# A change to a kernel

A Trainium2 kernel in raw Bass. Each change is traced through the code before it is run; then its result is given, and at the end why.

## The inputs

From the reference program:

~~~python
kernel_name = 'mk_decoder_preln_d1_seqx_r8_6795c0'
~~~

The reference program's inputs, by name, type and shape:

~~~text
x: float32 [128, 64, 128]
ctx_1024: float32 [128, 64, 128]
mask_BxS2_if1: int32 [128, 64]
L0_attn_Wq: float32 [128, 128]
L0_attn_Wk: float32 [128, 128]
L0_attn_Wv: float32 [128, 128]
L0_attn_Wo: float32 [128, 128]
L0_ffn_ln_scale: float32 [128]
L0_ffn_ln_bias: float32 [128]
L0_ffn_gate_w: float32 [8, 128]
L0_ffn_Wg: float32 [8, 128, 256]
L0_ffn_Wu: float32 [8, 128, 256]
L0_ffn_Wd: float32 [8, 256, 128]
L0_ffn_sWg: float32 [128, 256]
L0_ffn_sWu: float32 [128, 256]
L0_ffn_sWd: float32 [256, 128]
~~~

## The kernel

This version passes the check below. Parts that the changes do not touch are left out, as marked.

~~~python
import numpy as np
import concourse.bass as bass
from concourse import mybir
from contextlib import ExitStack
F32 = mybir.dt.float32
BF16 = mybir.dt.bfloat16
I32 = mybir.dt.int32
ALU = mybir.AluOpType
ACT = mybir.ActivationFunctionType
AX = mybir.AxisListType.X
P = 128
SEQS, T, D = 128, 64, 128
TOKENS = SEQS * T
H, DH = 16, 8
HALF = DH // 2
TILES = TOKENS // P
GT = 4
GROUPS = TILES // GT
GS = GT * P // T
GN = GT * P
R, C = 8, 2
# ... lines 22 to 24 left out
E, INTER, TOP = 8, 256, 2
CH = INTER // P
LN_EPS, DEN_EPS, TOP_EPS = 1e-5, 1e-6, 1e-5
SCALE = DH ** -0.5
MASKED = -1e9 / SCALE
REGION = TOKENS + P
TILE_MAX = (TOP * TOKENS + E * (P - 1)) // P
# ... lines 32 to 44 stand in the diff
CONST_AT = dict(zip(CONST, np.cumsum([0, *CONST.values()])[:-1].tolist()))
CONST_N = sum(CONST.values())
def shape_constants():
# ... lines 48 to 51 left out
    part("ident")[:] = np.eye(P)
# ... lines 53 to 67 left out
def on(g):
    return not isinstance(g, int) or 0 <= g < GROUPS
def since(g, first):
    return not isinstance(g, int) or g >= first
def decoder_block(nc, x, ctx, mask, wq, wk, wv, wo, ln_scale, ln_bias, gate_w, wg, wu, wd, swg, swu, swd,
                  consts, out):
    routed = nc.dram_tensor("routed", [E * REGION + SPARE * P, ROW], F32, kind="Internal").ap()
    mixed = nc.dram_tensor("mixed", [TOP * TOKENS, D], F32, kind="Internal").ap()
    with ExitStack() as stack:
        def sb(name, shape, dt=F32):
            return stack.enter_context(nc.sbuf_tensor(name, shape, dt))
        banks = [stack.enter_context(nc.psum_tensor(f"bank{n}", [P, 512], F32)) for n in range(8)]
        A_S, A_O, FRONT0, B_S, B_T, B_O, FRONT1 = 0, 1, 2, (3, 4), 5, 6, 7
        F_UP, F_HT, F_X, F_O = (0, 1, 2), (3, 4, 5), 6, 7
        X = sb("X", [P, TILES, D])
        xfT = sb("xfT", [P, TOKENS])
        con = sb("con", [P, CONST_N])
# ... lines 85 to 91 stand in the diff
        ones_row = sb("ones_row", [1, P], BF16)
# ... lines 93 to 98 stand in the diff
            const(n) for n in ("ident", "causal", "cos", "sin", "row", "half", "order"))
        a_stat = sb("a_stat", [P, GT, 6])
        a_mv = sb("a_mv", [P, GT, 2])
        a_rs = sb("a_rs", [P, GT])
        a_xn = sb("a_xn", [P, GT, D])
        a_xnT = sb("a_xnT", [P, GN])
        qk = sb("qk", [P, GT * 2 * D])
        rot = sb("rot", [P, GT * 2 * D])
        phi = sb("phi", [P, GT * 2 * D])
        qT = sb("qT", [P, 2, GN])
# ... lines 109 to 120 left out
        b_xn = sb("b_xn", [P, GT, D])
        ctxP = sb("ctxP", [P, GT, D])
        ctxD = sb("ctxD", [P, GS, D])
        maskB = sb("maskB", [P, GN], I32)
        ctxT = sb("ctxT", [P, 2, GN])
        bias_row = sb("bias_row", [1, 2, GN], BF16)
# ... lines 127 to 132 left out
        b_rec = sb("b_rec", [P, 2, R * C])
        b_y = sb("b_y", [P, 2, D])
# ... lines 135 to 142 stand in the diff
        c_p = sb("c_p", [P, GT, E])
        c_t = sb("c_t", [P, GT, E])
        c_pick = sb("c_pick", [P, TOP, GT, E])
        c_sel = sb("c_sel", [P, GT, E], BF16)
        c_m = sb("c_m", [P, GT])
        c_best = sb("c_best", [P, TOP, GT])
        c_pos = sb("c_pos", [P, GT, E])
        c_hit = sb("c_hit", [P, TOP, GT, E])
        c_at = sb("c_at", [P, GT, TOP])
        c_idx = sb("c_idx", [P, 2, GT, TOP], I32)
# ... lines 153 to 159 stand in the diff
        t_sq = sb("t_sq", [1, E, E])
        t_end = sb("t_end", [1, E])
# ... lines 162 to 170 left out
        s_h = Vblk[:, :, :, :, :, :].rearrange("p m b r c e -> p (m b r c e)")[:, 0:2 * CH * GN]\
            .rearrange("p (m c n) -> p m c n", m=2, c=CH)
        f_x = sb("f_x", [P, UNROLL, ROW])
        f_xT = sb("f_xT", [P, 3, P])
        f_sg, f_h, f_hT = (room[:, n * 3 * INTER:(n + 1) * 3 * INTER].rearrange("p (m i) -> p m i", i=INTER)
                           for room, n in ((qk[:, :], 0), (rot[:, :], 0), (Am[:, :, :].rearrange("p m n -> p (m n)"), 0)))
        f_y = sb("f_y", [P, UNROLL, D])
        y_in = Cblk[:, :, :, :, :, :, :].rearrange("p m b r c q e -> p (m b r c q e)")
        y_in2 = Kblk[:, :, :, :].rearrange("p m r n -> p (m r n)")
        names = """w_in x_in0 x_in1 con_in s_in ffw_in set_z set_ps set_cp set_ps2 set_d
            a_st a_ag a_ve a_rsd a_xnd a_xnT_ps a_xnTd a_qk_ps a_qkd a_v_ps a_vd a_r2 a_r1 a_rt a_mn a_ex a_ph
# ... lines 182 to 192 stand in the diff
        f_in = [S[f"f_in{u}"] for u in range(UNROLL)]
        f_out = [S[f"f_out{u}"] for u in range(UNROLL)]
# ... lines 195 to 200 left out
        mixed_v = mixed.rearrange("(o t p) d -> o p t d", o=TOP, p=P)
# ... lines 202 to 224 left out
        def routed_slots(eng, slot):
            for u in range(UNROLL):
                slot(0, u)
# ... lines 228 to 240 stand in the diff
            for n, w in enumerate((wq, wk, wv, wo)):
                sp.dma_start(a_xn[:, n, :], w).then_inc(S["w_in"], 16)
# ... lines 243 to 247 left out
            def load_ctx(j):
# ... lines 249 to 252 left out
                sp.dma_start(maskB[:, :], mask[bass.ds(j * GS, GS), :].rearrange("b k -> (b k)")
                             .rearrange("(o n) -> o n", o=1).to_broadcast([P, GN])).then_inc(S["b_in"], 16)
# ... lines 255 to 258 left out
            sp.wait_ge(S["set_z"], 1)
# ... lines 260 to 278 left out
            for e in range(E):
                at = sp.value_load(t_pad[0:1, e:e + 1], min_val=e * REGION, max_val=e * REGION + TOKENS)
                sp.dma_start(routed[bass.ds(at, P), :], pad[:, :]).then_inc(S["t_padded"], 16)
            sp.wait_ge(S["t_padded"], 16 * E)
            sp.wait_ge(S["t_spare"], 16)
            for m in range(2):
                sp.wait_ge(c_sc[m], 16 * GT * TOP * (GROUPS // 2))
            def load_tile(t, u):
                at = sp.value_load(t_row[0:1, bass.ds(t * UNROLL + u, 1)], min_val=0,
# ... lines 288 to 290 left out
                sp.dma_start(f_x[:, u, :], routed[bass.ds(at, P), :]).then_inc(f_in[u], 16)
# ... lines 292 to 296 left out
            for u in range(UNROLL):
                sp.wait_ge(f_out[u], 16 * TURNS)
            def load_mixed(i, u):
                sp.dma_start(y_in[:, u * GN:(u + 1) * GN].rearrange("p (t d) -> p t d", t=GT),
                             mixed_v[0][:, group(i), :]).then_inc(y_ld[u], 16)
                sp.dma_start(y_in2[:, u * GN:(u + 1) * GN].rearrange("p (t d) -> p t d", t=GT),
# ... lines 303 to 310 left out
        def _(pe):
            pe.wait_ge(S["con_in"], 16)
            pe.wait_ge(S["w_in"], 7 * 16)
            for n in range(4):
                pe.transpose(banks[0][:, n * D:(n + 1) * D], a_xn[:, n, :], ident)
# ... lines 316 to 324 stand in the diff
                if on(d):
                    pe.wait_ge(S["c_lg"], d + 1)
                elif since(f, 1):
                    pe.wait_ge(S["a_kcd"], C * f)
                for t in range(GT):
                    ins = pe.transpose(banks[FRONT0][:, t * P:(t + 1) * P], a_xn[:, t, :], ident)
# ... lines 331 to 351 left out
            def a_qk_T(f, h, c):
# ... lines 353 to 361 left out
                if on(c):
                    pe.wait_ge(S["c_xfTd"], 2 * c + 2)
# ... lines 364 to 376 left out
            def a_values(a, k, par):
# ... lines 378 to 385 left out
                for r in range(R):
                    at = t % 2 * H * E9 + r * C * E9
# ... lines 388 to 390 left out
            def a_out_T(h, f, d):
# ... lines 392 to 394 left out
                elif on(d):
                    pe.wait_ge(S["c_lg"], d + 1)
# ... lines 397 to 445 left out
            def b_values(b, k, par):
# ... lines 447 to 454 left out
                for rp in range(R // 2):
                    for c in range(C):
                        at = t % 2 * H * E9 + (rp * C + c) * 2 * E9
# ... lines 458 to 461 left out
            def c_norm_T(c, h, d, par):
                pe.wait_ge(S["c_xf"], GT * c + GT)
                if on(d):
                    pe.wait_ge(S["c_read"], d + 1)
# ... lines 466 to 469 left out
                ins.then_inc(S["c_xfT_ps"], 1)
            def c_logits(c, f):
                if on(f):
                    pe.wait_ge(S["a_kcd"], C * f + C)
                pe.wait_ge(S["c_xfTd"], 2 * c + 2)
# ... lines 475 to 477 left out
                ins.then_inc(S["c_lg_ps"], 1)
            def c_positions(d, h):
                pe.wait_ge(S["c_seld"], d + 1)
# ... lines 481 to 493 left out
                ins.then_inc(S["c_ps"], 1)
            def step(s, par):
                f, a, h, b, c, d = s + 1, s, s - 1, s - 2, s - 3, s - BEHIND
                odd = 1 - par
# ... lines 498 to 534 left out
            pe.wait_ge(S["c_xfTd"], 2 * GROUPS)
            pe.wait_ge(S["c_read"], GROUPS)
# ... lines 537 to 545 left out
            def shared_down(i, par):
# ... lines 547 to 549 left out
                for t in range(GT):
                    for c in range(CH):
                        ins = pe.matmul(banks[4 + par][:, t * D:(t + 1) * D], s_h[:, par, c, t * P:(t + 1) * P],
# ... lines 553 to 558 left out
            def tile_T(t, u):
                n = t * UNROLL + u
                pe.wait_ge(f_in[u], 16 * t + 16)
                if not is_first(t, u):
                    pe.wait_ge(S["f_xTd"], n)
                pe.transpose(banks[F_X][:, 0:P], f_x[:, u, 0:D], ident).then_inc(S["f_xT_ps"], 1)
            def tile_up(t, u):
# ... lines 566 to 579 stand in the diff
                e = pe.value_load(t_expert[0:1, bass.ds(n, 1)], min_val=0, max_val=E - 1)
                pe.wait_ge(S["f_hTd"], n + 1)
# ... lines 582 to 600 stand in the diff
            act.wait_ge(S["set_ps"], 1)
# ... lines 602 to 608 stand in the diff
            def a_norm_evac(f):
                act.wait_ge(S["a_xnT_ps"], f + 1)
                act.copy(a_xnT[:, :], banks[FRONT0][:, :]).then_inc(S["a_xnTd"], 1)
            def a_qk_evac(f):
                if since(f, 1):
                    act.wait_ge(S["a_ph"], f)
                for m, bank in enumerate((FRONT1, FRONT0)):
                    act.wait_ge(S["a_qk_ps"], 2 * f + m + 1)
                    act.copy(qk[:, m * GN:(m + 1) * GN], banks[bank][:, :]).then_inc(S["a_qkd"], 1)
            def a_v_evac(f, par):
                if since(f, 2):
                    act.wait_ge(S["a_av"], GS * (f - 1))
                act.wait_ge(S["a_v_ps"], f + 1)
                for c in range(C):
                    rows = slice(c * T, (c + 1) * T)
                    act.copy(Vblk[rows, par, :, :, c, 0:DH],
# ... lines 625 to 632 stand in the diff
                    act.wait_ge(S["a_qb"], GS * (f - 1))
                    act.wait_ge(S["a_s"], GS * (f - 1))
                act.copy(qT[:, par, :], banks[FRONT1][:, :]).then_inc(S["a_qTd"], 1)
                act.wait_ge(S["a_kT_ps"], f + 1)
                for c in range(C):
                    act.copy(Kc[c * T:(c + 1) * T, par, :, c, :], halves_of(FRONT0, c)).then_inc(S["a_kcd"], 1)
            def a_out_evac(h):
                act.wait_ge(S["a_yT_ps"], h + 1)
                act.copy(a_yT[:, :], banks[FRONT0][:, :]).then_inc(S["a_yTd"], 1)
            def b_norm_evac(h, par):
                act.wait_ge(S["b_qT_ps"], h + 1)
                if since(h, 2):
                    act.wait_ge(S["b_s"], GS * (h - 1))
                for c in range(C):
                    act.copy(Qc[c * T:(c + 1) * T, par, :, c, :], halves_of(FRONT1, c)).then_inc(S["b_qcd"], 1)
# ... lines 648 to 654 left out
            def b_probs_evac(b, k):
                act.wait_ge(S["b_eT_ps"], GS * b + k + 1)
                act.copy(ExT[:, k % 2].rearrange("p r c q -> p (r c q)"), banks[B_T][:, :]).then_inc(S["b_eTd"], 1)
            def c_norm_evac(c, par):
                act.wait_ge(S["c_xfT_ps"], c + 1)
                if since(c, 1):
                    act.wait_ge(S["c_lg_ps"], c)
                act.copy(c_xfT[:, :], banks[FRONT0][:, :]).then_inc(S["c_xfTd"], 1)
                act.copy(xfT[:, bass.ds(c * GN, GN)], banks[FRONT0][:, :]).then_inc(S["c_xfTd"], 1)
                act.copy(c_row[:, par, :, 1, 0:D], c_row[:, par, :, 0, 0:D]).then_inc(S["c_cp"], 1)
            def c_exp(c):
                act.wait_ge(S["c_lg"], c + 1)
                act.activation(c_p[:, :, :], c_p[:, :, :], ACT.Exp).then_inc(S["c_ex"], 1)
            def step(s, par):
                f, a, h, b, c, d = s + 1, s, s - 1, s - 2, s - 3, s - BEHIND
                odd = 1 - par
                for k in range(GS):
# ... lines 672 to 690 left out
                    if k == 4 and on(c):
                        c_norm_evac(c, odd)
# ... lines 693 to 695 left out
            def shared(i):
                for c in range(CH):
                    act.wait_ge(S["s_up"], i * CH + c + 1)
                    if since(i, 1):
                        act.wait_ge(S["s_hd"], (i - 1) * CH + c + 1)
                    act.activation(s_sg[:, c, :], banks[2 * c][:, :], ACT.Silu).then_inc(S["s_si"], 1)
            shared(0)
# ... lines 703 to 722 stand in the diff
                act.dma_start(tok_out[:, group(i), :], X[:, group(i), :]).then_inc(S["y_st"], 16)
        @block.gpsimd
        def _(pool):
            pool.memset(pad[:, :], 0.0).then_inc(S["set_z"], 1)
            pool.memset(rot[:, 0:P], 1.0).then_inc(S["set_z"], 1)
            pool.memset(Kc[:, :, :, :, :], 0.0).then_inc(S["set_z"], 1)
            pool.memset(Qc[:, :, :, :, :], 0.0).then_inc(S["set_z"], 1)
# ... lines 730 to 735 stand in the diff
            pool.wait_ge(S["con_in"], 16)
            for m in range(2):
# ... lines 738 to 743 left out
            ins.then_inc(S["set_z"], 1)
            def carry_wait(u):
                return pool.tensor_tensor(tick[:, u:u + 1], minus_half[:, 0:1], minus_half[:, 0:1], ALU.add)
            rows = row.rearrange("p (r o) -> p r o", o=1).to_broadcast([P, R, T])
# ... lines 748 to 753 stand in the diff
            def a_block(g, k, par):
                if k == 0:
                    pool.wait_ge(S["a_qTd"], g + 1)
                if since(g, 1) or k >= RING:
                    pool.wait_ge(S["a_s"], GS * g + k - RING + 1)
                build(Qblk, qT[:, par, :], k).then_inc(S["a_qb"], 1)
            def b_block(g, k, par):
                if k == 0:
                    pool.wait_ge(S["b_cTd"], g + 1)
                if since(g, 1) or k >= RING:
                    pool.wait_ge(S["b_s"], GS * g + k - RING + 1)
                build(Kblk, ctxT[:, par, :], k).then_inc(S["b_kb"], 1)
            def a_rope(f):
# ... lines 767 to 771 left out
                for half in range(2):
                    pool.tensor_tensor(dst[:, :, half, :], src[:, :, 1 - half, :],
                                       sin.rearrange("p (o f) -> p o f", o=1).to_broadcast([P, GT * 2 * H, HALF]),
                                       ALU.mult).then_inc(S["a_r2"], 1)
            def b_context(h, par, c):
                pool.wait_ge(S["b_in"], B_LOADS * 16 * (h + 1))
                if since(h, 2):
                    pool.wait_ge(S["b_av"], GS * (h - 1))
                src = ctxD[:, :, :].rearrange("p b (c r q e) -> p c q b r e", c=C, q=2, e=DH)
                for q in range(2):
                        mark = halves[:, q:q + 1].rearrange("p (a b o) -> p a b o", a=1, o=1)
                        pool.tensor_tensor(Cblk[:, par, :, :, c, q, 0:DH], src[:, c, q],
                                           mark.to_broadcast([P, GS, R // 2, DH]), ALU.mult).then_inc(S["b_cb"], 1)
            def c_scatter(d, par, t):
# ... lines 786 to 792 stand in the diff
                        .then_inc(c_sc[par], 16)
            def step(s, par):
                e, f, a, h, b, c, d = s + 2, s + 1, s, s - 1, s - 2, s - 3, s - BEHIND
                odd = 1 - par
                for k in range(GS):
                    if k == 3 and on(c):
                        rsqrt(c, c_rs, S["c_ve"], S["c_rsd"])
                    if k == 6 and on(h):
# ... lines 801 to 807 stand in the diff
                        a_block(g, n, odd if n < 2 else par)
                    g, n = slot_of(b, k + 2)
                    if on(g):
                        b_block(g, n, odd if n < 2 else par)
                    if k < C and on(h):
                        b_context(h, odd, k)
                    if k == 2 and on(f):
                        a_rope(f)
                    if k >= 5 and on(d):
                        c_scatter(d, par, k - 5)
# ... lines 818 to 835 stand in the diff
            dve.wait_ge(S["set_z"], 1)
            dve.memset(pad[:, D + 1:D + 2].bitcast(I32), NOWHERE).then_inc(S["set_d"], 1)
            dve.wait_ge(S["con_in"], 16)
            dve.tensor_copy(before[:, :], const("before")).then_inc(S["set_d"], 1)
            dve.tensor_copy(c_base[:, :], const("region")).then_inc(S["set_d"], 1)
            dve.tensor_copy(c_place[:, :, :].rearrange("p t n -> p (t n)"), const("place")).then_inc(S["set_d"], 1)
            dve.wait_ge(S["w_in"], 7 * 16)
            dve.wait_ge(S["set_ps"], 1)
            dve.tensor_scalar(gateT[:, :], banks[1][:, 0:E], lnp[:, 0:1], None, ALU.mult).then_inc(S["set_d"], 1)
            dve.tensor_scalar(rot[:, P:P + E], banks[1][:, 0:E], lnp[:, 1:2], None, ALU.mult).then_inc(S["set_d"], 1)
            dve.wait_ge(S["set_cp"], 3)
            def statistics(i, src, stat, mv, rs, s_st, s_ag, s_ve):
                for t in range(GT):
                    dve.bn_stats(stat[:, t, :], src(t)).then_inc(s_st, 1)
                dve.wait_ge(s_st, GT * i + GT)
                dve.memset(rs[:, :], LN_EPS)
                for t in range(GT):
                    dve.bn_aggr(mv[:, t, :], stat[:, t, :]).then_inc(s_ag, 1)
                dve.wait_ge(s_ag, GT * i + GT)
                dve.tensor_tensor(rs[:, :], rs[:, :], mv[:, :, 1], ALU.add).then_inc(s_ve, 1)
# ... lines 856 to 862 left out
            def a_statistics(f):
                dve.wait_ge(S["x_in0" if isinstance(f, int) and f == 0 else "x_in1"], 16)
                statistics(f, x_tile(f), a_stat, a_mv, a_rs, S["a_st"], S["a_ag"], S["a_ve"])
            def a_norm(f):
                if since(f, 1):
                    dve.wait_ge(S["a_xnT_ps"], f)
                normalise(f, x_tile(f), a_mv, a_rs, lambda t: a_xn[:, t, :], S["a_rsd"], S["a_xnd"])
            def a_rotate(f):
                dve.wait_ge(S["a_qkd"], 2 * f + 2)
                n = GT * 2 * H * 2
                dve.tensor_tensor(rot[:, :].rearrange("p (n f) -> p n f", f=HALF),
                                  qk[:, :].rearrange("p (n f) -> p n f", f=HALF),
                                  cos.rearrange("p (o f) -> p o f", o=1).to_broadcast([P, n, HALF]), ALU.mult)\
                    .then_inc(S["a_r1"], 1)
            def a_rotate2(f):
                dve.wait_ge(S["a_r1"], f + 1)
                dve.wait_ge(S["a_r2"], 2 * f + 2)
                for half, op in ((0, ALU.subtract), (1, ALU.add)):
# ... lines 881 to 888 stand in the diff
            def a_mask(a, k):
                dve.wait_ge(S["a_s"], GS * a + k + 1)
                dve.tensor_tensor(Am[:, k % 2, :].rearrange("p (r n) -> p r n", n=T),
                                  banks[A_S][:, :].rearrange("p (r n) -> p r n", n=T),
                                  causal.rearrange("p (o n) -> p o n", o=1).to_broadcast([P, R, T]), ALU.mult)\
                    .then_inc(S["a_am"], 1)
            def a_divide(g, m):
# ... lines 896 to 899 left out
                dve.reciprocal(a_rec[:, :, :], a_den[:, :, :]).then_inc(S["a_rc"], 1)
                dve.wait_ge(S["a_rc"], 2 * g + m + 1)
                if m == 0 and since(g, 1):
                    dve.wait_ge(S["a_yT_ps"], g)
                for t in range(2):
# ... lines 905 to 907 left out
                    dve.tensor_tensor(dst, src, rec, ALU.mult).then_inc(S["a_yd"], 1)
# ... lines 909 to 928 left out
            def b_max(b, k):
# ... lines 930 to 933 left out
                dve.tensor_scalar(shift[:, k, :], mx[:, k, :], -SCALE, None, ALU.mult).then_inc(S["b_mh"], 1)
            def b_divide(g, m):
                dve.wait_ge(S["b_av"], GS * g + (m + 1) * (GS // 2))
                num = banks[B_O][:, 0:2 * H * E9].rearrange("p (t n e) -> p t n e", t=2, e=E9)
                dve.reciprocal(b_rec[:, :, :], num[:, :, :, DH]).then_inc(S["b_rc"], 1)
                dve.wait_ge(S["b_rc"], 2 * g + m + 1)
                for t in range(2):
                    for c in range(C):
# ... lines 942 to 945 left out
                        ins = dve.tensor_tensor(dst, src, rec, ALU.mult)
# ... lines 947 to 949 left out
                dve.tensor_tensor(xs, xs, b_y[:, :, :], ALU.add).then_inc(S["b_x2"], 1)
                if m == 1:
                    dve.wait_ge(S["b_x2"], 2 * g + 2)
            def c_statistics(c):
                statistics(c, x_tile(c), c_stat, c_mv, c_rs, S["c_st"], S["c_ag"], S["c_ve"])
            def c_norm(c, par):
# ... lines 956 to 1007 stand in the diff
                dve.tensor_tensor(c_pos[:, :, :], bank[:, 0:GT * E].rearrange("p (t e) -> p t e", e=E),
                                  per_expert(c_base[:, :]), ALU.add).then_inc(S["c_posd"], 1)
                dve.wait_ge(S["c_posd"], d + 1)
                dve.tensor_tensor(c_base[:, :], c_base[:, :], bank[:, GT * E:(GT + 1) * E], ALU.add).then_inc(S["c_read"], 1)
                dve.tensor_tensor(c_hit[:, :, :, :], c_pick[:, :, :, :],
                                  c_pos[:, :, :].rearrange("p (o t) e -> p o t e", o=1).to_broadcast([P, TOP, GT, E]),
                                  ALU.mult).then_inc(S["c_hitd"], 1)
                dve.wait_ge(S["c_hitd"], d + 1)
                dve.tensor_reduce(c_at[:, :, :].rearrange("p t n -> p n t"), c_hit[:, :, :, :], AX, ALU.add)\
                    .then_inc(S["c_atd"], 1)
                dve.wait_ge(S["c_atd"], d + 1)
                dve.tensor_copy(c_idx[:, par, :, :], c_at[:, :, :]).then_inc(S["c_idxd"], 1)
            def step(s, par):
                e, f, a, h, b, c, d = s + 2, s + 1, s, s - 1, s - 2, s - 3, s - BEHIND
                odd = 1 - par
                for k in range(GS):
# ... lines 1024 to 1033 left out
                    if k % 4 == 1:
                        g, m = (b, 0) if k == 5 else (b - 1, 1)
                        if on(g):
# ... lines 1037 to 1042 stand in the diff
                        c_statistics(c)
                    if k == 3 and on(d):
                        c_index(d, par)
                    if k == 3 and on(f):
                        a_rotate2(f)
                    if k == 3 and on(c):
                        c_norm(c, odd)
# ... lines 1050 to 1052 left out
                        b_statistics(h)
                    if k == 6 and on(h):
# ... lines 1055 to 1066 stand in the diff
                links[0] += 1
                ins.then_inc(S["t_ch"], 1)
                dve.wait_ge(S["t_ch"], links[0])
            dve.wait_ge(S["c_read"], GROUPS)
# ... lines 1071 to 1074 left out
            link(dve.tensor_scalar(t_int[:, :], t_cnt[:, :], float(P - 1), None, ALU.add))
# ... lines 1076 to 1078 left out
            link(dve.tensor_tensor(t_sq[:, :, :], const("upto")[0:1, :].rearrange("p (a b) -> p a b", b=E),
                                   nt.to_broadcast([1, E, E]), ALU.mult))
# ... lines 1081 to 1087 left out
            link(dve.tensor_scalar(t_st[:, :], t_st[:, :], float(P), None, ALU.mult))
            link(dve.scalar_tensor_tensor(t_row[:, :], t_e[:, :], float(REGION), t_st[:, :], ALU.mult, ALU.add))
            dve.tensor_scalar(t_expert[:, :], t_e[:, :], float(E - 1), None, ALU.min).then_inc(S["t_done"], 1)
            def shared_up(i, par):
                for c in range(CH):
                    dve.wait_ge(S["s_si"], i * CH + c + 1)
                    dve.tensor_tensor(s_h[:, par, c, :], s_sg[:, c, :], banks[2 * c + 1][:, :], ALU.mult)\
                        .then_inc(S["s_hd"], 1)
            def shared_add(i, par):
                dve.wait_ge(S["s_dn"], i + 1)
                xs = X[:, group(i), :]
                dve.tensor_tensor(xs, xs, banks[4 + par][:, :].rearrange("p (t d) -> p t d", t=GT), ALU.add)\
                    .then_inc(S["s_ac"], 1)
# ... lines 1101 to 1116 stand in the diff
                dve.wait_ge(y_ld[u], 32 * (i // Y_RING + 1))
                xs = X[:, group(i), :].rearrange("p t d -> p (t d)")
                dve.tensor_tensor(xs, xs, y_in[:, u * GN:(u + 1) * GN], ALU.add).then_inc(S["y_ad"], 1)
                dve.wait_ge(S["y_ad"], i + 1)
                dve.tensor_tensor(xs, xs, y_in2[:, u * GN:(u + 1) * GN], ALU.add).then_inc(S["y_sum"], 1)
# ... lines 1122 to 1142 left out
~~~

## The check

Each version is built for the chip and then run in the instruction-level simulator with its race detector on. The run must end, and the outputs must be finite and agree with the reference within bounds. A version can fail by a data race, a semaphore race, a deadlock, NaN or inf, wrong values, a read of memory that it has not written, or a refusal by the build. The simulator fills memory that was never written with NaN and refuses most reads of bytes that still belong to an earlier tile.

## Change 1, to the kernel above

~~~diff
--- before.py
+++ after.py
@@ -32,13 +32,13 @@
 SPARE = TILE_MAX - TOP * TOKENS // P
 ROW = D + 2
 NOWHERE = 1 << 20
-UNROLL = 5
+UNROLL = 9
 TURNS = TILE_MAX // UNROLL
-THIRD = (0, 1, 2, 0, 1)
+LAG = 3
 TILE_BITS = 7
-C_STEPS = 24
+C_STEPS = 21
 B_LOADS = 4
-SET_ZERO, SET_DVE = 10, 6
+SET_ZERO, SET_DVE = 11, 6
 Y_RING = 4
 CONST = {"ident": P, "causal": T, "cos": HALF, "sin": HALF, "row": R, "half": C, "order": E, "before": P,
          "region": E, "place": GT * TOP, "upto": E * E, "tile": TILE_MAX}
@@ -85,7 +85,7 @@
         wqkvT = sb("wqkvT", [P, 3 * D])
         woT = sb("woT", [P, D])
         gateT = sb("gateT", [P, E])
-        gate_sum = sb("gate_sum", [P, 2, E])
+        gate_sum = sb("gate_sum", [P, E])
         lnp = sb("lnp", [P, 2])
         shared_up_w = sb("shared_up_w", [P, 2, INTER])
         shared_down_w = sb("shared_down_w", [P, CH, D])
@@ -93,6 +93,7 @@
         before = sb("before", [P, P], BF16)
         ones = sb("ones", [P, P], BF16)
         minus_half = sb("minus_half", [P, GT])
+        epsilon = sb("epsilon", [P, GT])
         def const(name):
             return con[:, CONST_AT[name]:CONST_AT[name] + CONST[name]]
         ident, causal, cos, sin, row, halves, order = (
@@ -135,8 +136,6 @@
         c_stat = sb("c_stat", [P, GT, 6])
         c_mv = sb("c_mv", [P, GT, 2])
         c_rs = sb("c_rs", [P, GT])
-        c_stat2 = sb("c_stat2", [P, GT, 6])
-        c_mv2 = sb("c_mv2", [P, GT, 2])
         c_rs2 = sb("c_rs2", [P, GT])
         c_row = sb("c_row", [P, 2, GT, TOP, ROW])
         c_xfT = sb("c_xfT", [P, GN])
@@ -153,7 +152,7 @@
         c_place = sb("c_place", [P, GT, TOP])
         c_base = sb("c_base", [P, E])
         pad = sb("pad", [P, ROW])
-        tick = sb("tick", [P, UNROLL + 1])
+        tick = sb("tick", [P, 2])
         t_cnt = sb("t_cnt", [1, E])
         t_int = sb("t_int", [1, E], I32)
         t_nt = sb("t_nt", [1, E])
@@ -182,11 +181,11 @@
             a_qT_ps a_qTd a_kT_ps a_kcd a_qb a_s a_am a_av a_dn a_rc a_yd a_yT_ps a_yTd a_o a_x1
             b_st b_ag b_ve b_rsd b_xnd b_qT_ps b_qcd b_in b_cT_ps b_cTd b_bi b_kb b_cb b_s b_mx b_mh
             b_e b_eT_ps b_eTd b_av b_rc b_yd b_x2
-            c_st c_ag c_ve c_rsd c_xf c_cp c_st2 c_ag2 c_ve2 c_rsd2 c_xfT_ps c_xfTd c_lg_ps c_ch c_lg c_ex c_seld
+            c_st c_ag c_ve c_rsd c_xf c_cp c_v1 c_v2 c_ve2 c_rsd2 c_xfT_ps c_xfTd c_lg_ps c_ch c_lg c_ex c_seld
             c_ps c_posd c_hitd c_atd c_read c_idxd c_sc0 c_sc1
             t_ch t_done t_spare t_padded
             s_up s_si s_hd s_dn s_ac
-            f_in0 f_in1 f_in2 f_in3 f_in4 f_xT_ps f_xTd f_up f_si f_hd f_hT_ps f_hTd f_dn f_yd f_tick f_out0 f_out1 f_out2 f_out3 f_out4
+            f_in0 f_in1 f_in2 f_in3 f_in4 f_in5 f_in6 f_in7 f_in8 f_xT_ps f_xTd f_up f_si f_hd f_hT_ps f_hTd f_dn f_yd f_tick f_out0 f_out1 f_out2 f_out3 f_out4 f_out5 f_out6 f_out7 f_out8
             y_ld0 y_ld1 y_ld2 y_ld3 y_ad y_sum y_st""".split()
         S = {n: stack.enter_context(nc.semaphore(n)) for n in names}
         c_sc = [S["c_sc0"], S["c_sc1"]]
@@ -228,13 +227,13 @@
             with eng.Fori(1, TURNS) as t:
                 for u in range(UNROLL):
                     slot(t, u)
-            slot(TURNS, 0)
-        def is_tile(t):
-            return not isinstance(t, int) or t < TURNS
+            for u in range(LAG):
+                slot(TURNS, u)
+        def tile_of(t, u, back):
+            t, u = (t, u - back) if u >= back else (t - 1, u - back + UNROLL)
+            return None if isinstance(t, int) and not 0 <= t < TURNS else (t, u)
         def is_first(t, u):
             return isinstance(t, int) and t == 0 and u == 0
-        def before_tile(t, u):
-            return (t, u - 1) if u else (t - 1, UNROLL - 1)
         @block.sync
         def _(sp):
             sp.dma_start(con[:, :], consts).then_inc(S["con_in"], 16)
@@ -316,9 +315,7 @@
             pe.transpose(banks[1][:, 0:E], b_xn[0:E, 0, :], ident[0:E, 0:E]).then_inc(S["set_ps"], 1)
             pe.wait_ge(S["set_z"], SET_ZERO)
             pe.wait_ge(S["set_d"], SET_DVE)
-            pe.matmul(banks[1][:, E:2 * E], rot[:, 0:P], gateT[:, :], start=True, stop=True)
-            pe.matmul(banks[1][:, 2 * E:3 * E], rot[:, 0:P], rot[:, P:P + E], start=True, stop=True)\
-                .then_inc(S["set_ps2"], 1)
+            pe.matmul(banks[1][:, E:2 * E], rot[:, 0:P], rot[:, P:P + E], start=True, stop=True).then_inc(S["set_ps2"], 1)
             pe.wait_ge(S["set_cp"], 3)
             def a_norm_T(f, d):
                 pe.wait_ge(S["a_xnd"], GT * f + GT)
@@ -566,14 +563,14 @@
                 n = t * UNROLL + u
                 e = pe.value_load(t_expert[0:1, bass.ds(n, 1)], min_val=0, max_val=E - 1)
                 pe.wait_ge(S["f_xTd"], n + 1)
-                pe.matmul(banks[F_UP[THIRD[u]]][:, :], f_xT[:, THIRD[u], :],
+                pe.matmul(banks[F_UP[u % 3]][:, :], f_xT[:, u % 3, :],
                           wup[:, bass.ds(e, 1), :, :].rearrange("p o m i -> p (o m i)"), start=True, stop=True)\
                     .then_inc(S["f_up"], 1)
             def hidden_T(t, u):
                 pe.wait_ge(S["f_hd"], t * UNROLL + u + 1)
                 for c in range(CH):
-                    ins = pe.transpose(banks[F_HT[THIRD[u]]][:, c * P:(c + 1) * P],
-                                       f_h[:, THIRD[u], c * P:(c + 1) * P], ident)
+                    ins = pe.transpose(banks[F_HT[u % 3]][:, c * P:(c + 1) * P],
+                                       f_h[:, u % 3, c * P:(c + 1) * P], ident)
                 ins.then_inc(S["f_hT_ps"], 1)
             def tile_down(t, u):
                 n = t * UNROLL + u
@@ -582,19 +579,15 @@
                 if not is_first(t, u):
                     pe.wait_ge(S["f_yd"], n)
                 for c in range(CH):
-                    ins = pe.matmul(banks[F_O][:, 0:D], f_hT[:, THIRD[u], c * P:(c + 1) * P],
+                    ins = pe.matmul(banks[F_O][:, 0:D], f_hT[:, u % 3, c * P:(c + 1) * P],
                                     wdn[:, bass.ds(e, 1), c, :].rearrange("p o d -> p (o d)"),
                                     start=(c == 0), stop=(c == CH - 1))
                 ins.then_inc(S["f_dn"], 1)
             def slot(t, u):
-                if is_tile(t):
-                    tile_T(t, u)
-                if not is_first(t, u):
-                    hidden_T(*before_tile(t, u))
-                if is_tile(t):
-                    tile_up(t, u)
-                if not is_first(t, u):
-                    tile_down(*before_tile(t, u))
+                for stage, back in ((tile_up, 1), (tile_T, 0), (tile_down, 3), (hidden_T, 2)):
+                    tile = tile_of(t, u, back)
+                    if tile:
+                        stage(*tile)
             routed_slots(pe, slot)
         @block.scalar
         def _(act):
@@ -602,7 +595,7 @@
             act.copy(wqkvT[:, :], banks[0][:, 0:3 * D]).then_inc(S["set_cp"], 1)
             act.copy(woT[:, :], banks[0][:, 3 * D:4 * D]).then_inc(S["set_cp"], 1)
             act.wait_ge(S["set_ps2"], 1)
-            act.copy(gate_sum[:, :, :], banks[1][:, E:3 * E].rearrange("p (n e) -> p n e", e=E)).then_inc(S["set_cp"], 1)
+            act.copy(gate_sum[:, :], banks[1][:, E:2 * E]).then_inc(S["set_cp"], 1)
             act.wait_ge(S["set_z"], SET_ZERO)
             def halves_of(bank, c):
                 return banks[bank][c * T:(c + 1) * T, :].rearrange("p (b n) -> p b n", n=T)
@@ -625,8 +618,10 @@
                              banks[FRONT1][rows, :].rearrange("p (b r e) -> p b r e", r=R, e=DH))\
                         .then_inc(S["a_vd"], 1)
             def a_exp(f):
+                act.wait_ge(S["a_rt"], 2 * f + 2)
+                act.activation(qk[:, :], rot[:, :], ACT.Relu, scale=-1.0).then_inc(S["a_mn"], 1)
                 act.wait_ge(S["a_mn"], f + 1)
-                act.activation(qk[:, :], qk[:, :], ACT.Exp).then_inc(S["a_ex"], 1)
+                act.activation(qk[:, :], qk[:, :], ACT.Exp, scale=-1.0).then_inc(S["a_ex"], 1)
             def a_qk_T_evac(f, par):
                 act.wait_ge(S["a_qT_ps"], f + 1)
                 if since(f, 2):
@@ -703,20 +698,21 @@
             with act.Fori(1, GROUPS) as i:
                 shared(i)
             act.wait_ge(S["s_ac"], GROUPS)
-            def tile_start(t, u):
+            def tile_T_evac(t, u):
                 n = t * UNROLL + u
                 act.wait_ge(S["f_xT_ps"], n + 1)
-                act.copy(f_xT[:, THIRD[u], :], banks[F_X][:, 0:P]).then_inc(S["f_xTd"], 1)
-                act.wait_ge(S["f_up"], n + 1)
-                act.activation(f_sg[:, THIRD[u], :], banks[F_UP[THIRD[u]]][:, 0:INTER], ACT.Silu).then_inc(S["f_si"], 1)
+                act.copy(f_xT[:, u % 3, :], banks[F_X][:, 0:P]).then_inc(S["f_xTd"], 1)
+            def tile_silu(t, u):
+                act.wait_ge(S["f_up"], t * UNROLL + u + 1)
+                act.activation(f_sg[:, u % 3, :], banks[F_UP[u % 3]][:, 0:INTER], ACT.Silu).then_inc(S["f_si"], 1)
             def tile_end(t, u):
                 act.wait_ge(S["f_dn"], t * UNROLL + u + 1)
                 act.activation(f_y[:, u, :], banks[F_O][:, 0:D], ACT.Copy, scale=f_x[:, u, D:D + 1]).then_inc(S["f_yd"], 1)
             def slot(t, u):
-                if is_tile(t):
-                    tile_start(t, u)
-                if not is_first(t, u):
-                    tile_end(*before_tile(t, u))
+                for stage, back in ((tile_silu, 1), (tile_T_evac, 0), (tile_end, 3)):
+                    tile = tile_of(t, u, back)
+                    if tile:
+                        stage(*tile)
             routed_slots(act, slot)
             for i in range(GROUPS):
                 act.wait_ge(S["y_sum"], i + 1)
@@ -730,6 +726,7 @@
             pool.memset(ones_row[:, :], 1.0).then_inc(S["set_z"], 1)
             pool.memset(ones[:, :], 1.0).then_inc(S["set_z"], 1)
             pool.memset(minus_half[:, :], -0.5).then_inc(S["set_z"], 1)
+            pool.memset(epsilon[:, :], LN_EPS).then_inc(S["set_z"], 1)
             pool.memset(Vblk[:, :, :, :, :, :], 0.0).then_inc(S["set_z"], 1)
             pool.memset(Cblk[:, :, :, :, :, :, :], 0.0).then_inc(S["set_z"], 1)
             pool.wait_ge(S["set_z"], SET_ZERO - 1)
@@ -748,6 +745,13 @@
             def rsqrt(i, rs, s_ve, s_rs):
                 pool.wait_ge(s_ve, i + 1)
                 pool.tensor_tensor(rs[:, :], rs[:, :], minus_half[:, :], ALU.pow).then_inc(s_rs, 1)
+            def c_variance(c):
+                pool.wait_ge(S["c_rsd"], c + 1)
+                pool.tensor_tensor(c_rs2[:, :], c_mv[:, :, 1], c_rs[:, :], ALU.mult).then_inc(S["c_v1"], 1)
+                pool.wait_ge(S["c_v1"], c + 1)
+                pool.tensor_tensor(c_rs2[:, :], c_rs2[:, :], c_rs[:, :], ALU.mult).then_inc(S["c_v2"], 1)
+                pool.wait_ge(S["c_v2"], c + 1)
+                pool.tensor_tensor(c_rs2[:, :], c_rs2[:, :], epsilon[:, :], ALU.add).then_inc(S["c_ve2"], 1)
             def build(dst, src, k):
                 return pool.tensor_tensor(dst[:, k % RING, :, :], src[:, k * T:(k + 1) * T].rearrange("p (o n) -> p o n", o=1)
                                           .to_broadcast([P, R, T]), rows, ALU.mult)
@@ -786,7 +790,7 @@
                 if t == 0:
                     pool.wait_ge(S["c_idxd"], d + 1)
                     pool.wait_ge(S["c_cp"], d + 1)
-                    carry_wait(UNROLL)
+                    carry_wait(1)
                 for n in range(TOP):
                     pool.indirect_dma_start(routed[:, :], bass.IndirectOffsetOnAxis(ap=c_idx[:, par, t, n:n + 1], axis=0),
                                             c_row[:, par, t, n, :], None, bounds_check=E * REGION - 1, oob_is_err=False)\
@@ -801,7 +805,9 @@
                         rsqrt(h, b_rs, S["b_ve"], S["b_rsd"])
                     if k == 7 and on(e):
                         rsqrt(e, a_rs, S["a_ve"], S["a_rsd"])
-                    if k == 7 and on(c):
+                    if k == 4 and on(c):
+                        c_variance(c)
+                    if k == 5 and on(c):
                         rsqrt(c, c_rs2, S["c_ve2"], S["c_rsd2"])
                     g, n = slot_of(a, k + 2)
                     if on(g):
@@ -818,18 +824,19 @@
                     if k == 0 and on(d - 1):
                         c_scatter(d - 1, odd, 3)
             steps(pool, step)
-            def slot(t, u):
-                if is_first(t, u):
-                    return
-                t, u = before_tile(t, u)
+            def tile_scatter(t, u):
                 pool.wait_ge(S["f_yd"], t * UNROLL + u + 1)
-                if since(t, 1):
-                    pool.wait_ge(S["f_tick"], t * UNROLL + u + 1 - UNROLL)
-                carry_wait(u).then_inc(S["f_tick"], 1)
+                if not is_first(t, u):
+                    pool.wait_ge(S["f_tick"], t * UNROLL + u)
+                carry_wait(0).then_inc(S["f_tick"], 1)
                 pool.indirect_dma_start(mixed[:, :],
                                         bass.IndirectOffsetOnAxis(ap=f_x[:, u, D + 1:D + 2].bitcast(I32), axis=0),
                                         f_y[:, u, :], None, bounds_check=TOP * TOKENS - 1, oob_is_err=False)\
                     .then_inc(f_out[u], 16)
+            def slot(t, u):
+                tile = tile_of(t, u, LAG)
+                if tile:
+                    tile_scatter(*tile)
             routed_slots(pool, slot)
         @block.vector
         def _(dve):
@@ -881,8 +888,6 @@
                     v = rot[:, :].rearrange("p (n s f) -> p n s f", s=2, f=HALF)[:, :, half, :]
                     w = phi[:, :].rearrange("p (n s f) -> p n s f", s=2, f=HALF)[:, :, half, :]
                     dve.tensor_tensor(v, v, w, op).then_inc(S["a_rt"], 1)
-                dve.wait_ge(S["a_rt"], 2 * f + 2)
-                dve.tensor_scalar(qk[:, :], rot[:, :], 0.0, None, ALU.min).then_inc(S["a_mn"], 1)
             def a_feature(f):
                 dve.wait_ge(S["a_ex"], f + 1)
                 dve.scalar_tensor_tensor(phi[:, :], rot[:, :], 0.0, qk[:, :], ALU.max, ALU.add).then_inc(S["a_ph"], 1)
@@ -956,52 +961,53 @@
                 if since(c, 2):
                     dve.wait_ge(c_sc[par], 16 * TOP * GT // 2 * (c - par))
                 normalise(c, x_tile(c), c_mv, c_rs, lambda t: c_row[:, par, t, 0, 0:D], S["c_rsd"], S["c_xf"])
-            def c_statistics2(c, par):
-                dve.wait_ge(S["c_xf"], GT * c + GT)
-                statistics(c, lambda t: c_row[:, par, t, 0, 0:D], c_stat2, c_mv2, c_rs2, S["c_st2"], S["c_ag2"], S["c_ve2"])
             def per_token(v):
                 return v.rearrange("p (t o) -> p t o", o=1).to_broadcast([P, GT, E])
             def per_expert(v):
                 return v.rearrange("p (o e) -> p o e", o=1).to_broadcast([P, GT, E])
-            def c_route(c, par):
-                done = [0]
-                def chain(ins):
-                    done[0] += 1
+            def c_chain(c):
+                def chain(ins, n):
                     ins.then_inc(S["c_ch"], 1)
-                    dve.wait_ge(S["c_ch"], C_STEPS * c + done[0])
+                    dve.wait_ge(S["c_ch"], C_STEPS * c + n)
+                return chain
+            hit = c_hit[:, 0, :, :]
+            def c_softmax(c):
+                chain = c_chain(c)
                 dve.wait_ge(S["c_rsd2"], c + 1)
-                chain(dve.scalar_tensor_tensor(c_m[:, :], c_mv2[:, :, 0], -1.0, c_rs2[:, :], ALU.mult, ALU.mult))
-                chain(dve.tensor_tensor(c_t[:, :, :], per_expert(gate_sum[:, 0, :]), per_token(c_m[:, :]), ALU.mult))
-                chain(dve.tensor_tensor(c_t[:, :, :], c_t[:, :, :], per_expert(gate_sum[:, 1, :]), ALU.add))
                 dve.wait_ge(S["c_lg_ps"], c + 1)
                 logits = banks[FRONT0][:, 0:GT * E].rearrange("p (t e) -> p t e", e=E)
-                chain(dve.tensor_tensor(c_p[:, :, :], logits, per_token(c_rs2[:, :]), ALU.mult))
-                chain(dve.tensor_tensor(c_p[:, :, :], c_p[:, :, :], c_t[:, :, :], ALU.add))
-                chain(dve.tensor_reduce(c_m[:, :], c_p[:, :, :], AX, ALU.max))
+                chain(dve.tensor_tensor(c_p[:, :, :], logits, per_token(c_rs2[:, :]), ALU.mult), 1)
+                chain(dve.tensor_tensor(c_p[:, :, :], c_p[:, :, :], per_expert(gate_sum[:, :]), ALU.add), 2)
+                chain(dve.tensor_reduce(c_m[:, :], c_p[:, :, :], AX, ALU.max), 3)
                 dve.tensor_tensor(c_p[:, :, :], c_p[:, :, :], per_token(c_m[:, :]), ALU.subtract).then_inc(S["c_lg"], 1)
-                dve.wait_ge(S["c_ex"], c + 1)
-                chain(dve.tensor_reduce(c_m[:, :], c_p[:, :, :], AX, ALU.add))
-                chain(dve.reciprocal(c_m[:, :], c_m[:, :]))
-                chain(dve.tensor_tensor(c_t[:, :, :], c_p[:, :, :], per_token(c_m[:, :]), ALU.mult))
-                hit = c_hit[:, 0, :, :]
-                for n in range(TOP):
-                    chain(dve.tensor_reduce(c_best[:, n, :], c_t[:, :, :], AX, ALU.max))
-                    chain(dve.tensor_tensor(hit, c_t[:, :, :], per_token(c_best[:, n, :]), ALU.is_equal))
-                    chain(dve.tensor_tensor(hit, hit, per_expert(order), ALU.mult))
-                    chain(dve.tensor_reduce(c_m[:, :], hit, AX, ALU.max))
-                    chain(dve.tensor_tensor(c_pick[:, n, :, :], per_expert(order), per_token(c_m[:, :]), ALU.is_equal))
-                    if n == 0:
-                        chain(dve.scalar_tensor_tensor(c_t[:, :, :], c_pick[:, 0, :, :], -2.0, c_t[:, :, :],
-                                                       ALU.mult, ALU.add))
+            def c_best_of(c, n, chain, at):
+                chain(dve.tensor_reduce(c_best[:, n, :], c_t[:, :, :], AX, ALU.max), at)
+                chain(dve.tensor_tensor(hit, c_t[:, :, :], per_token(c_best[:, n, :]), ALU.is_equal), at + 1)
+                chain(dve.tensor_tensor(hit, hit, per_expert(order), ALU.mult), at + 2)
+                chain(dve.tensor_reduce(c_m[:, :], hit, AX, ALU.max), at + 3)
+                chain(dve.tensor_tensor(c_pick[:, n, :, :], per_expert(order), per_token(c_m[:, :]), ALU.is_equal), at + 4)
+            def c_probabilities(d):
+                chain = c_chain(d)
+                dve.wait_ge(S["c_ex"], d + 1)
+                chain(dve.tensor_reduce(c_m[:, :], c_p[:, :, :], AX, ALU.add), 4)
+                chain(dve.reciprocal(c_m[:, :], c_m[:, :]), 5)
+                chain(dve.tensor_tensor(c_t[:, :, :], c_p[:, :, :], per_token(c_m[:, :]), ALU.mult), 6)
+            def c_first(d):
+                chain = c_chain(d)
+                c_best_of(d, 0, chain, 7)
+                chain(dve.scalar_tensor_tensor(c_t[:, :, :], c_pick[:, 0, :, :], -2.0, c_t[:, :, :], ALU.mult, ALU.add), 12)
+            def c_second(d):
+                c_best_of(d, 1, c_chain(d), 13)
                 dve.tensor_tensor(c_sel[:, :, :], c_pick[:, 0, :, :], c_pick[:, 1, :, :], ALU.add).then_inc(S["c_seld"], 1)
-                chain(dve.scalar_tensor_tensor(c_m[:, :], c_best[:, 0, :], TOP_EPS, c_best[:, 1, :], ALU.add, ALU.add))
-                chain(dve.reciprocal(c_m[:, :], c_m[:, :]))
+            def c_weights(d, par):
+                chain = c_chain(d)
+                chain(dve.scalar_tensor_tensor(c_m[:, :], c_best[:, 0, :], TOP_EPS, c_best[:, 1, :], ALU.add, ALU.add), 18)
+                chain(dve.reciprocal(c_m[:, :], c_m[:, :]), 19)
                 dve.tensor_tensor(c_row[:, par, :, :, D].rearrange("p t n -> p n t"), c_best[:, :, :],
                                   c_m[:, :].rearrange("p (o t) -> p o t", o=1).to_broadcast([P, TOP, GT]), ALU.mult)
                 chain(dve.tensor_copy(c_row[:, par, :, :, D + 1:ROW].bitcast(I32).rearrange("p t n o -> p t (n o)"),
-                                      c_place[:, :, :]))
-                chain(dve.tensor_scalar(c_place[:, :, :], c_place[:, :, :], float(GN), None, ALU.add))
-                assert done[0] == C_STEPS
+                                      c_place[:, :, :]), 20)
+                chain(dve.tensor_scalar(c_place[:, :, :], c_place[:, :, :], float(GN), None, ALU.add), C_STEPS)
             def c_index(d, par):
                 dve.wait_ge(S["c_ps"], d + 1)
                 bank = banks[FRONT0]
@@ -1037,6 +1043,14 @@
                             b_divide(g, m)
                     if k == 0 and on(h):
                         b_context(h, odd)
+                    if k == 0 and on(d):
+                        c_probabilities(d)
+                    if k == 1 and on(d):
+                        c_first(d)
+                    if k == 2 and on(d):
+                        c_second(d)
+                    if k == 4 and on(d):
+                        c_weights(d, par)
                     if k == 2 and on(f):
                         a_rotate(f)
                     if k == 2 and on(c):
@@ -1055,12 +1069,10 @@
                         b_norm(h)
                     if k == 6 and on(e):
                         a_statistics(e)
-                    if k == 6 and on(c):
-                        c_statistics2(c, odd)
                     if k == 7 and on(e):
                         a_norm(e)
                     if k == 7 and on(c):
-                        c_route(c, odd)
+                        c_softmax(c)
             steps(dve, step)
             links = [0]
             def link(ins):
@@ -1101,16 +1113,16 @@
             shared_slots(dve, shared_up, shared_add)
             def hidden(t, u):
                 dve.wait_ge(S["f_si"], t * UNROLL + u + 1)
-                dve.tensor_tensor(f_h[:, THIRD[u], :], f_sg[:, THIRD[u], :], banks[F_UP[THIRD[u]]][:, INTER:2 * INTER],
+                dve.tensor_tensor(f_h[:, u % 3, :], f_sg[:, u % 3, :], banks[F_UP[u % 3]][:, INTER:2 * INTER],
                                   ALU.mult).then_inc(S["f_hd"], 1)
             def hidden_evac(t, u):
                 dve.wait_ge(S["f_hT_ps"], t * UNROLL + u + 1)
-                dve.tensor_copy(f_hT[:, THIRD[u], :], banks[F_HT[THIRD[u]]][:, 0:INTER]).then_inc(S["f_hTd"], 1)
+                dve.tensor_copy(f_hT[:, u % 3, :], banks[F_HT[u % 3]][:, 0:INTER]).then_inc(S["f_hTd"], 1)
             def slot(t, u):
-                if not is_first(t, u):
-                    hidden_evac(*before_tile(t, u))
-                if is_tile(t):
-                    hidden(t, u)
+                for stage, back in ((hidden, 1), (hidden_evac, 2)):
+                    tile = tile_of(t, u, back)
+                    if tile:
+                        stage(*tile)
             routed_slots(dve, slot)
             for i in range(GROUPS):
                 u = i % Y_RING
~~~

### Trace

1. Hunks in order.
- Constants: UNROLL 5→9, THIRD out, LAG=3, C_STEPS 24→21, SET_ZERO 11.
- Buffers: gate_sum `[P, E]`, new epsilon, c_stat2/c_mv2 gone, tick `[P, 2]`; f_x and f_y grow with UNROLL.
- Semaphores: c_st2/c_ag2 out, c_v1/c_v2 in, f_in5-8 and f_out5-8 in.
- routed_slots: an epilogue of LAG slots; tile_of replaces is_tile and before_tile.
- PE: one set-up matmul dropped; slots run up, T, down, hidden_T at back 1, 0, 3, 2.
- ACT: gate_sum copy; a_exp gains a Relu; slots run silu, T_evac, end at back 1, 0, 3.
- Pool: epsilon memset, c_variance, `carry_wait(1)`, rsqrt of c_rs2 moved to k==5, scatter at back 3.
- DVE: min removed from a_rotate2; c_route split into c_softmax (k==7) and, for d, c_probabilities k==0, c_first k==1, c_second k==2, c_weights k==4; routed hidden/hidden_evac at back 1, 2.

2. Trip counts. TILE_MAX = (16384 + 1016)//128 = 135 = 9·15, so TURNS = 15 and no tile is lost. At slot (0,0), back 1 gives t = -1, so None. At (15,0): up is (14,8), hidden_T (14,7), down (14,6). At (15,2) only down (14,8) remains. Since 9 % 3 = 0, `u % 3` equals n % 3 across turns. Inside the Fori, t-1 is symbolic, as before_tile already produced. Counts agree.

3. Routed pipeline at slot n: can it stall? PE up(n-1) waits f_xTd n, from evac(n-1) in ACT's slot n-1. down(n-3) waits evac(n-3) in DVE's slot n-1, fed by hidden_T(n-3) in PE's slot n-1. hidden_T(n-2) waits hidden(n-2), DVE's slot n-1. Every wait points to an earlier slot, or to an earlier stage of the same slot on another engine. No cycle.

4. Ring-of-three reuse. F_UP bank: up(n-1) overwrites up(n-4)'s output. PE has already waited f_hd n-2 in hidden_T(n-3), and hidden(n-4) is covered by that, as is silu(n-4) through f_si. f_h: hidden(n-1) overwrites what hidden_T(n-4) read; DVE waited f_hT_ps n-3 in evac(n-4). F_HT: down(n-3) waited f_hTd n-2, beyond evac(n-5). f_hT: the wait on f_hT_ps follows down(n-3), whose f_yd wait shows down(n-4) finished. f_xT: silu(n-1) waited f_up n before evac(n) writes. F_X and F_O keep their waits on f_xTd and f_yd. These close.

5. tick. `pool.wait_ge(S["f_tick"], t * UNROLL + u)` for tile n demands n increments, the earlier tiles' ticks, so column 0 is written serially. c_scatter uses column 1.

6. Set-up counts. Pool has one more memset with an increment, and SET_ZERO rises by one, so epsilon is initialised before `pool.wait_ge(S["set_z"], SET_ZERO - 1)` passes. gate_sum takes columns E:2E, which the remaining matmul (start=True) writes; set_cp still reaches 3.

7. a_exp. Relu(-x), then Exp(-that), equals exp(min(x, 0)). ACT now waits `a_rt` 2f+2 itself, and a_mn orders the Exp after the Relu. qk was read by DVE's a_r1 and Pool's a_r2; a_rotate2 waits both before a_rt is incremented. No gap.

8. c_variance. var·rs·rs + eps is the variance of the normalised row, whose mean is zero, so dropping the mean term is sound. Are c_mv and c_rs overwritten early? c_softmax(c) waits `c_rsd2` before the next c_statistics on DVE. c_rs2 is rewritten only after c_rsd c+2, which follows that c_statistics and so c_softmax's waited reads. c_v1 and c_v2 separate the dependent Pool ops.

9. Chain numbering. Softmax 1-3, probabilities 4-6, first 7-12, second 13-17, weights 18-21: 21 in all, matching C_STEPS. With d one step behind c, they run in that order before softmax of the next group. BEHIND is not printed; the par/odd use of c_row and the single c_p fit 4.

10. c_p and c_m. c_probabilities waits c_ex, which follows c_lg, so the subtract has read c_m. c_sel: c_index(d-1) waited c_ps, so PE's earlier reads are over. PE's c_positions now gets c_seld at DVE k==2; its place in PE's step is left out, so a stall there cannot be judged.

11. c_row columns D and D+1. Who tells Pool that they are written? c_weights(d, par) writes `c_row[:, par, :, :, D]` and `c_row[:, par, :, :, D + 1:ROW]` at DVE k==4. c_scatter(d, par, 0) runs at Pool k==5 and its DMA reads `c_row[:, par, t, n, :]`, all 130 columns. Its waits are `c_idxd` d+1 and `c_cp` d+1. c_idxd is incremented by the last copy of c_index, at DVE k==3, before c_weights is issued. c_cp comes from ACT's copy of columns 0:D one step earlier. In the old code all of c_route came before c_index, so c_idxd covered these columns; now it does not.

12. Could another Pool wait cover it? rsqrt(c_rs2) at k==5 and c_variance hang on c_rsd, hence on c_ve from DVE k==2. a_block at k==5 has n = 7 and waits a_s at 8a + 8 - RING. y_in2 needs 4·512 elements of Kblk, so RING is at least 4 and the wait is at most 8a+4: score 3 on PE, which needs no DVE work of k==4 on any printed line. b_block has the same form. The c_ch waits are DVE's alone. rsqrt(h) at Pool k==6 depends on b_statistics, perhaps after c_weights, but only t = 1 onward could gain. For t = 0 nothing printed orders the DMA read after the DVE write. The Trainium skill's architecture page says engines run in parallel and synchronise only through semaphores, so being one k later on Pool gives no order.

13. Rest. f_x and f_y grow by 4·(520+512) = 4128 bytes per partition; the total cannot be formed because many allocations are left out. Semaphores rise by 8. New operands are SBUF on Pool, and ACT reads SBUF, all legal.

14. Weighing. The routed pipeline closes. The scatter of token tile 0 of every group reads routing weights and destination indices that DVE writes with no semaphore between them. That lack of order holds on any schedule, so the race detector should report it at the first active d. Stale weights or places would be the visible result otherwise. Space and PE's hidden step order remain smaller doubts.

Verdict before the run: it fails with a data race (chance of passing: 7 in 100).

### Result

The version failed with a data race.

~~~text
RaceCondition: Single-core race (core 0)
WRITE(c_row) without proper synchronization with prior op READ(c_row) that updates c_sc0 to 16, but this WRITE only waited on c_sc0 >= 0. The prior op is SDMA packets on SWDGE queue 0 (qPoolDynamic) engines 0,1,2,3,4,5,6,7,8,9,10,11,12,13,14,15 (#0 on engine 0).
Prior Instruction I-7023 :  PL DMACopy out=[dt.float32@routed_set:[[130, 67456], [1, 130]]] in=[dt.float32@c_row_set:[[2080, 128], [1, 130]], dt.int32@c_idx_set:[[16, 128], [1, 1]], R[Pool_val_66559_7021]] queue=qPoolDynamic mode=Copy oob_is_err=False cce_op=AluOpType.bypass single_packet=False ant_dge_precooked=False  update:S[c_sc0]+=16
Current Instruction I-8496 : DVE TensorTensor wait:S[c_ch]>=19 out=[dt.float32@c_row_set+128:[[2080, 128], [130, 2], [260, 4]]] in=[dt.float32@c_best_set:[[8, 128], [1, 8]], dt.float32@c_m_set:[[4, 128], [0, 2], [1, 4]]] op=AluOpType.mult 
~~~

## Why change 1 failed

Another version passed the same check. Against the failing version:

~~~diff
--- before.py
+++ after.py
@@ -182,7 +182,7 @@
             b_st b_ag b_ve b_rsd b_xnd b_qT_ps b_qcd b_in b_cT_ps b_cTd b_bi b_kb b_cb b_s b_mx b_mh
             b_e b_eT_ps b_eTd b_av b_rc b_yd b_x2
             c_st c_ag c_ve c_rsd c_xf c_cp c_v1 c_v2 c_ve2 c_rsd2 c_xfT_ps c_xfTd c_lg_ps c_ch c_lg c_ex c_seld
-            c_ps c_posd c_hitd c_atd c_read c_idxd c_sc0 c_sc1
+            c_ps c_posd c_hitd c_atd c_read c_idxd c_tick c_sc0 c_sc1
             t_ch t_done t_spare t_padded
             s_up s_si s_hd s_dn s_ac
             f_in0 f_in1 f_in2 f_in3 f_in4 f_in5 f_in6 f_in7 f_in8 f_xT_ps f_xTd f_up f_si f_hd f_hT_ps f_hTd f_dn f_yd f_tick f_out0 f_out1 f_out2 f_out3 f_out4 f_out5 f_out6 f_out7 f_out8
@@ -790,7 +790,10 @@
                 if t == 0:
                     pool.wait_ge(S["c_idxd"], d + 1)
                     pool.wait_ge(S["c_cp"], d + 1)
-                    carry_wait(1)
+                    pool.wait_ge(S["c_ch"], C_STEPS * d + C_STEPS)
+                    if since(d, 1):
+                        pool.wait_ge(S["c_tick"], d)
+                    carry_wait(1).then_inc(S["c_tick"], 1)
                 for n in range(TOP):
                     pool.indirect_dma_start(routed[:, :], bass.IndirectOffsetOnAxis(ap=c_idx[:, par, t, n:n + 1], axis=0),
                                             c_row[:, par, t, n, :], None, bounds_check=E * REGION - 1, oob_is_err=False)\
~~~

The message names `c_weights` of group 0. Its multiply into column D (`c_row_set+128`) carries `wait:S[c_ch]>=19`, and C_STEPS·0 + 19 = 19. The prior read, I-7023, is the first scatter (t = 0, n = 0): it takes all 130 columns and raises c_sc0 to 16.

Pool issues it at k==5 after waiting only for `c_idxd` and `c_cp`. DVE raises c_idxd in `c_index` at k==3, before `c_weights` at k==4, and ACT's c_cp covers only columns 0:D. In this run the DMA read came first, so the checker reports the later write as unordered. In the kernel before the change, `c_route` preceded `c_index` in DVE's program, so c_idxd covered columns D and D+1.

The cure is `pool.wait_ge(S["c_ch"], C_STEPS * d + C_STEPS)`: step 21 comes after both column writes on DVE, whose queue the Trainium skill's PSUM page calls strict FIFO. It orders the data as intended. The c_tick lines order `tick`, not this pair.

The rule, from the skill's architecture page, is that engines synchronise only through semaphores. A chip (not run) could therefore scatter stale weights and places.

The trace in hindsight. The forecast was right. Step 11 decided it: `c_idxd` is raised at k==3, `c_weights` writes at k==4, and the scatter reads every column at k==5. Step 12 tested the other Pool waits and found no cover; its view of PE rests on left-out score lines, and the reported missing order bears it out. Step 8 slips in one phrase: var·rs·rs alone is the variance of the normalised row, and `epsilon` is added to it before the rsqrt of `c_rs2`; nothing in the verdict rests on it. The recounts hold: 135 = 9·15, 3+3+6+5+4 = 21 chain steps, 4·(520+512) = 4128 bytes, 8 more semaphores. Step 9 guessed at BEHIND. The doors on space and on PE's place for `c_positions` close as far as the simulator goes: the failing version built and ran to the race, and the passing version changes neither.

To carry over. When a chain of producer steps is split and its tail moves past the instruction that signals a consumer, list every column the consumer's DMA reads and check that its semaphore is raised after the last write to each. A later loop index on another engine gives no order.
